# Expert phase: second matmul, bias-and-gate step and scatter-add handed over per 128-slot block instead of per tile

A Trainium2 kernel in raw Bass, reviewed for correctness before it was run.

## The reference

~~~python
import numpy as np
import jax
import jax.numpy as jnp
def _softmax(x, axis=-1):
    return jax.nn.softmax(x, axis=axis)
def _gelu(x):
    return jax.nn.gelu(x, approximate=True)
def _silu(x):
    return jax.nn.silu(x)
def _sigmoid(x):
    return jax.nn.sigmoid(x)
def _layernorm(x, axis=-1, eps=1e-05):
    m = jnp.mean(x, axis=axis, keepdims=True)
    v = jnp.var(x, axis=axis, keepdims=True)
    return (x - m) / jnp.sqrt(v + eps)
def _scatter_add(tgt, idx, src, axis=0):
    return tgt.at[idx].add(src)
def _segment_sum(src, seg, n):
    return jax.ops.segment_sum(src, seg, n)
kernel_name = 'mk_flamingo_gated_d1_seqx_r4_1dc17b'
def setup_inputs(seed: int=0):
    np.random.seed(seed)
    _w = jnp.asarray
    def _rec_inputs():
        import jax
        import jax.numpy as jnp
        _rk = jax.random.key(seed)
        x = -0.0002928 + 1 * jax.random.normal(jax.random.fold_in(_rk, 1), (4, 1024, 256), jnp.float32)
        _lenS = 1024 - jax.random.randint(jax.random.fold_in(_rk, 7), (4,), 0, max(1, 1024 // 4) + 1, jnp.int32)
        _lenS2 = 77 - jax.random.randint(jax.random.fold_in(_rk, 8), (4,), 0, max(1, 77 // 4) + 1, jnp.int32)
        _ctx_1024P = jax.random.normal(jax.random.fold_in(_rk, 11), (4, 16, 256), jnp.float32)
        _ctx_1024c = jax.random.dirichlet(jax.random.fold_in(_rk, 511), 0.3 * jnp.ones((16,), jnp.float32), (4, 77))
        _ctx_1024t = jnp.einsum('bsk,bkd->bsd', _ctx_1024c, _ctx_1024P)
        _ctx_1024t = _ctx_1024t * jax.lax.rsqrt(jnp.mean(jnp.square(_ctx_1024t)) + 1e-12) * 0.953939
        ctx_1024 = -1.39393e-06 + 0.999914 * (_ctx_1024t + 0.3 * jax.random.normal(jax.random.fold_in(_rk, 611), (4, 77, 256), jnp.float32))
        _g = jax.random.normal(jax.random.fold_in(_rk, 9001), (2, 1), jnp.float32)
        _g = jnp.sign(_g) * jnp.maximum(jnp.abs(_g), 1.0) + (_g == 0) * 1.0
        g_xattn = _g[0]
        g_ffn = _g[1]
        return (x, ctx_1024, g_xattn, g_ffn)
    x, ctx_1024, g_xattn, g_ffn = _rec_inputs()
    def _L0_xattn_setup():
        import jax, jax.numpy as jnp
        import numpy as np
        import math
        HEADS = 16
        D_MODEL = 256
        D_K = D_MODEL // HEADS
        key = jax.random.key(seed)
        ks = jax.random.split(key, 11)
        B, S = (2, 512)
        s = 1.0 / math.sqrt(D_MODEL)
        return {'q': jax.random.normal(ks[0], (B, S, D_MODEL), jnp.float32), 'k': jax.random.normal(ks[1], (B, S, D_MODEL), jnp.float32), 'v': jax.random.normal(ks[2], (B, S, D_MODEL), jnp.float32), 'Wq': jax.random.normal(ks[3], (D_MODEL, D_MODEL), jnp.float32) * s, 'bq': jax.random.normal(ks[4], (D_MODEL,), jnp.float32) * s, 'Wk': jax.random.normal(ks[5], (D_MODEL, D_MODEL), jnp.float32) * s, 'bk': jax.random.normal(ks[6], (D_MODEL,), jnp.float32) * s, 'Wv': jax.random.normal(ks[7], (D_MODEL, D_MODEL), jnp.float32) * s, 'bv': jax.random.normal(ks[8], (D_MODEL,), jnp.float32) * s, 'Wo': jax.random.normal(ks[9], (D_MODEL, D_MODEL), jnp.float32) * s, 'bo': jax.random.normal(ks[10], (D_MODEL,), jnp.float32) * s}
    _L0_xattn_all = _L0_xattn_setup()
    _L0_xattn_in = {k: v for k, v in _L0_xattn_all.items() if k in ('Wq', 'bq', 'Wk', 'bk', 'Wv', 'bv', 'Wo', 'bo')}
    del _L0_xattn_all
    def _L0_ffn_setup():
        import jax, jax.numpy as jnp
        import numpy as np
        EMBED_DIM = 256
        HIDDEN_DIM = 1024
        NUM_EXPERTS = 8
        TOP_K = 2
        key = jax.random.key(seed)
        ks = jax.random.split(key, 4)
        std1 = float(np.sqrt(2.0 / EMBED_DIM))
        std2 = float(np.sqrt(2.0 / HIDDEN_DIM))
        x = jax.random.normal(ks[0], (1, 512, EMBED_DIM), dtype=jnp.float32)
        w_router = jax.random.normal(ks[1], (EMBED_DIM, NUM_EXPERTS), dtype=jnp.float32) * 0.02
        w1 = jax.random.normal(ks[2], (NUM_EXPERTS, EMBED_DIM, HIDDEN_DIM), dtype=jnp.float32) * std1
        b1 = jnp.zeros((NUM_EXPERTS, HIDDEN_DIM), dtype=jnp.float32)
        w2 = jax.random.normal(ks[3], (NUM_EXPERTS, HIDDEN_DIM, EMBED_DIM), dtype=jnp.float32) * std2
        b2 = jnp.zeros((NUM_EXPERTS, EMBED_DIM), dtype=jnp.float32)
        return {'x': x, 'w_router': w_router, 'w1': w1, 'b1': b1, 'w2': w2, 'b2': b2}
    _L0_ffn_all = _L0_ffn_setup()
    _L0_ffn_in = {k: v for k, v in _L0_ffn_all.items() if k in ('w_router', 'w1', 'b1', 'w2', 'b2')}
    del _L0_ffn_all
    return {'x': x, 'ctx_1024': ctx_1024, 'g_xattn': g_xattn, 'g_ffn': g_ffn, 'L0_xattn_Wq': _L0_xattn_in['Wq'], 'L0_xattn_bq': _L0_xattn_in['bq'], 'L0_xattn_Wk': _L0_xattn_in['Wk'], 'L0_xattn_bk': _L0_xattn_in['bk'], 'L0_xattn_Wv': _L0_xattn_in['Wv'], 'L0_xattn_bv': _L0_xattn_in['bv'], 'L0_xattn_Wo': _L0_xattn_in['Wo'], 'L0_xattn_bo': _L0_xattn_in['bo'], 'L0_ffn_w_router': _L0_ffn_in['w_router'], 'L0_ffn_w1': _L0_ffn_in['w1'], 'L0_ffn_b1': _L0_ffn_in['b1'], 'L0_ffn_w2': _L0_ffn_in['w2'], 'L0_ffn_b2': _L0_ffn_in['b2']}
def reference(x, ctx_1024, g_xattn, g_ffn, L0_xattn_Wq, L0_xattn_bq, L0_xattn_Wk, L0_xattn_bk, L0_xattn_Wv, L0_xattn_bv, L0_xattn_Wo, L0_xattn_bo, L0_ffn_w_router, L0_ffn_w1, L0_ffn_b1, L0_ffn_w2, L0_ffn_b2):
    import jax
    import jax.numpy as jnp
    def _L0_xattn_ref(q, k, v, Wq, bq, Wk, bk, Wv, bv, Wo, bo):
        import jax, jax.numpy as jnp
        import numpy as np
        import math
        HEADS = 16
        D_MODEL = 256
        D_K = D_MODEL // HEADS
        B, S, _ = q.shape
        def proj(x, W, b):
            y = x @ W.T + b
            return y.reshape(B, -1, HEADS, D_K).transpose(0, 2, 1, 3)
        qh, kh, vh = (proj(q, Wq, bq), proj(k, Wk, bk), proj(v, Wv, bv))
        scores = jnp.abs(jnp.einsum('bhsd,bhtd->bhst', qh, kh) / math.sqrt(D_K))
        attn = jax.nn.softmax(scores, axis=-1)
        out = jnp.einsum('bhst,bhtd->bhsd', attn, vh)
        concat = out.transpose(0, 2, 1, 3).reshape(B, S, D_MODEL)
        return concat @ Wo.T + bo
    def _L0_ffn_ref(x, w_router, w1, b1, w2, b2):
        import jax, jax.numpy as jnp
        import numpy as np
        EMBED_DIM = 256
        HIDDEN_DIM = 1024
        NUM_EXPERTS = 8
        TOP_K = 2
        orig_shape = x.shape
        xf = x.reshape(-1, EMBED_DIM)
        logits = xf @ w_router
        probs = jax.nn.softmax(logits, axis=-1)
        topk_w, topk_idx = jax.lax.top_k(probs, TOP_K)
        mask = jax.nn.one_hot(topk_idx, NUM_EXPERTS, dtype=xf.dtype)
        weights = jnp.sum(topk_w[..., None] * mask, axis=1)
        h = jnp.einsum('te,ieh->tih', xf, w1) + b1
        h = jax.nn.gelu(h)
        out = jnp.einsum('tih,ihe->tie', h, w2) + b2
        out = jnp.sum(out * weights[..., None], axis=1)
        return out.reshape(orig_shape)
    x = x + jnp.tanh(g_xattn[0]) * _L0_xattn_ref(_layernorm(x, axis=-1), ctx_1024, ctx_1024, L0_xattn_Wq, L0_xattn_bq, L0_xattn_Wk, L0_xattn_bk, L0_xattn_Wv, L0_xattn_bv, L0_xattn_Wo, L0_xattn_bo)
    x = x + jnp.tanh(g_ffn[0]) * _L0_ffn_ref(_layernorm(x, axis=-1), L0_ffn_w_router, L0_ffn_w1, L0_ffn_b1, L0_ffn_w2, L0_ffn_b2)
    return x
_drawn_inputs = setup_inputs
def setup_inputs(seed=0):
    import zlib
    import numpy as np
    out = dict(_drawn_inputs(seed))
    spreads = {'L0_ffn_b1': (0.0, 0.376), 'L0_ffn_b2': (0.0, 0.384)}
    factors = {}
    for name, (base, spread) in spreads.items():
        noise = np.random.default_rng([zlib.crc32(name.encode()), seed]).standard_normal(out[name].shape)
        drawn = base * np.exp(spread * noise) if base else spread * noise
        out[name] = jnp.asarray(drawn.astype(out[name].dtype))
    for name, factor in factors.items():
        out[name] = (out[name] * factor).astype(out[name].dtype)
    return out
~~~

## The kernel before

This version passed the check below.

Parts that the change does not touch are left out, as marked.

~~~python
from contextlib import ExitStack
import concourse.bass as bass
from concourse import mybir
F32 = mybir.dt.float32
F16 = mybir.dt.float16
BF16 = mybir.dt.bfloat16
I32 = mybir.dt.int32
U32 = mybir.dt.uint32
ALU = mybir.AluOpType
ACT = mybir.ActivationFunctionType
AX = mybir.AxisListType
P = 128
BATCH, SEQ, D = 4, 1024, 256
KEYS = 77
HEADS = 16
DH = D // HEADS
E = 8
HID = 1024
TOKENS = BATCH * SEQ
LN_EPS = 1e-5
KC = D // P
HC = HID // P
PAIR = 2 * P
PAIRS = TOKENS // PAIR
PAIRS_PER_BATCH = SEQ // PAIR
HALF_HEADS = HEADS // KC
SCORES = HEADS * KEYS
QUAD = 4 * KEYS
PCH = -(-SCORES // P)
VW = DH + 1
POOL_PIECES = 4
EARLY_PIECES = 13
LATE_PIECES = 17
VCOLS = 3 * VW
SLOTS = 256
SB = SLOTS // P
MAX_TILES = TOKENS * 2 // SLOTS + E - 1
FULL_TILES = MAX_TILES - 2 * (E - 1)
RUNS = 2 * E
REGION = TOKENS + SLOTS
ROUTED = E * REGION + SLOTS
ROW = D + E + 1
W_SCALE = 64.0
# ... lines 44 to 68 left out
def ready(eng, sem, item, per=1, part=None):
# ... lines 70 to 72 left out
    eng.wait_ge(sem, value)
def settled(eng, sem, item, per=1, part=None):
    ready(eng, sem, item, per, part)
    eng.nop(nofuse=True)
# ... lines 77 to 94 left out
def setup_phase(nc, t, k):
    banks = k.banks
    with ExitStack() as ctx:
        def sb(name, shape, dt=F32):
            return ctx.enter_context(nc.sbuf_tensor(name, shape, dt))
        def sem(name):
            return ctx.enter_context(nc.semaphore(name))
# ... lines 102 to 131 left out
        def spread_keys(eng, half, out, c, batches):
            for b in batches:
                eng.tensor_tensor(
                    out[:, b, c * HALF_HEADS * KEYS:(c + 1) * HALF_HEADS * KEYS].rearrange("p (h k) -> p h k", k=KEYS),
                    half[:, c, b * KEYS:(b + 1) * KEYS].unsqueeze(1).to_broadcast([P, HALF_HEADS, KEYS]),
                    head_mask[:].unsqueeze(2).to_broadcast([P, HALF_HEADS, KEYS]),
                    ALU.mult).then_inc(spread, 1)
        POOL_BATCHES = BATCH // 2
        with nc.Block() as block:
# ... lines 141 to 177 left out
            def _(pool):
# ... lines 179 to 205 left out
                pool.wait_ge(k.stats1, 4)
                pool.tensor_scalar(k.var_eps[:, 0], k.mv[:, 0, :, 1:2], LN_EPS, None, ALU.add).then_inc(k.factors1, 1)
                pool.wait_ge(k.factors1, 1)
                pool.tensor_tensor(k.rstd[:, 0], k.var_eps[:, 0],
# ... lines 210 to 218 left out
            def _(dve):
# ... lines 220 to 224 left out
                dve.wait_ge(consts, 4)
                dve.tensor_scalar(k.region_of[:], k.expert_no[:], float(REGION), None, ALU.mult).then_inc(consts, 1)
                def copy_turned(i):
                    dve.wait_ge(wt_done, i + 1)
                    dve.tensor_copy(turned[i][:].rearrange("p c o -> p (c o)"), banks[:, 4 + i, :]).then_inc(wt_sb, 1)
                def key_low_half(c):
                    dve.wait_ge(key_sb, c + 1)
                    dve.scalar_tensor_tensor(key_lo[:, c], banks[:, c, 0:BATCH * KEYS],
                                             k.bias_t[:, n_bias + KC + c:n_bias + KC + c + 1], key_hi[:, c],
                                             ALU.add, ALU.subtract).then_inc(key_lo_sb, 1)
                for i in range(2):
                    copy_turned(i)
# ... lines 237 to 245 left out
                for tile in range(2):
                    dve.tensor_scalar(k.x_norm[:, tile], k.x_in[:, 0, tile], k.mv[:, 0, tile, 0:1],
                                      k.rstd[:, 0, tile, 0:1], ALU.subtract, ALU.mult).then_inc(k.norm1, 1)
                key_low_half(1)
                copy_turned(2)
# ... lines 251 to 261 left out
                for c in range(KC):
                    dve.scalar_tensor_tensor(k.q_lo[:, 0, c], banks[:, 2, c * PAIR:(c + 1) * PAIR],
                                             k.bias_t[:, n_bias + c:n_bias + c + 1], k.q_hi[:, 0, c],
                                             ALU.add, ALU.subtract).then_inc(k.q_lo_sb, 1)
                dve.wait_ge(tanh_sb, 1)
                dve.wait_ge(ld_bo, 16)
                dve.tensor_scalar(k.gated_bo[:], bo_b[:], k.gates[:, 0:1], None, ALU.mult).then_inc(consts, 1)
            @block.tensor
            def _(pe):
# ... lines 271 to 321 left out
def attention_phase(nc, t, k, out, routed):
    S, A, B, C, DB = k.banks[:, 0:4], k.banks[:, 4], k.banks[:, 5], k.banks[:, 6], k.banks[:, 7]
    n_bias = E * HC
    HALF_LAYER = KC * HID // 2
    NT = MAX_TILES + 1
    x_rows = t["x"].rearrange("b s d -> (b s) d").rearrange("(j t p) d -> j p t d", t=2, p=P)
    out_rows = out[0:TOKENS, :].rearrange("(j t p) d -> j p t d", t=2, p=P)
    with ExitStack() as ctx:
        def sb(name, shape, dt=F32):
            return ctx.enter_context(nc.sbuf_tensor(name, shape, dt))
        def sem(name):
            return ctx.enter_context(nc.semaphore(name))
# ... lines 334 to 387 left out
        FACTOR_OPS = (2, 4)
        ROUTER_OPS = 12
        PLACE_OPS = 5
        count_ps, plan_consts, plan = (sem(n) for n in ("count_ps", "plan_consts", "plan"))
        PLAN_OPS = 20
# ... lines 393 to 399 left out
        with nc.Block() as block:
            @block.sync
            def _(sp):
                place_values(sp, k, value_pieces()[EARLY_PIECES:LATE_PIECES], k.v_placed[0])
                def step(m, par):
# ... lines 405 to 418 left out
                    if exists(j):
                        ready(sp, x2_sb, j)
                        sp.dma_start(out_rows[bass.ds(j, 1)].rearrange("a p t d -> p (a t) d"), x_res[:, pj])\
                            .then_inc(x2_st[pj], 16)
                    j, mj, pj = item(m, par, 0)
                    if exists(j):
                        ready(sp, norm2, j - 2, 2)
                        ready(sp, x2_st[pj], mj - 1, 16)
                        sp.dma_start(x_res[:, pj], x_rows[bass.ds(j, 1)].rearrange("a p t d -> p (a t) d"))\
                            .then_inc(x_res_ld[pj], 16)
                    if isinstance(j, int) and j == 0:
# ... lines 430 to 442 left out
            def _(pool):
                def norm_factors(n, stat, factors, used, j):
                    ready(pool, used, j - 1, 2)
                    settled(pool, stat, j, 4)
                    pool.tensor_scalar(var_eps[:, n], mv[:, n, :, 1:2], LN_EPS, None, ALU.add)\
                        .then_inc(factors, 1)
                    if n == 1:
                        pool.tensor_scalar(neg_mean[:], mv[:, n, :, 0:1], -1.0, None, ALU.mult)\
                            .then_inc(factors, 1)
                    ready(pool, factors, j, FACTOR_OPS[n], FACTOR_OPS[n] // 2)
                    pool.tensor_tensor(rstd[:, n], var_eps[:, n],
                                       k.minus_half[:].unsqueeze(2).to_broadcast([P, 2, 1]), ALU.pow)\
                        .then_inc(factors, 1)
                    if n == 1:
                        ready(pool, factors, j, 4, 3)
                        pool.tensor_tensor(offset[:], neg_mean[:], rstd[:, n], ALU.mult).then_inc(factors, 1)
                def step(m, par):
                    j, mj, pj = item(m, par, -2)
# ... lines 461 to 463 left out
                    if exists(j):
                        ready(pool, router, j, ROUTER_OPS)
                        pool.tensor_tensor(weighed[:], mask[:], share[:].unsqueeze(3).to_broadcast([P, 2, 2, E]),
                                           ALU.mult).then_inc(row_sb, 1)
                        pool.tensor_copy(row[:, pj, :, ROW - 1:ROW].bitcast(I32),
                                         k.token_no[:, bass.ds(2 * j, 2)].unsqueeze(2)).then_inc(row_sb, 1)
                        ready(pool, row_sb, j, 3, 1)
                        pool.tensor_tensor(row[:, pj, :, D:D + E], weighed[:, :, 0], weighed[:, :, 1], ALU.add)\
                            .then_inc(row_sb, 1)
                    j, mj, pj = item(m, par, -3)
                    if exists(j):
                        ready(pool, row_sb, j, 3)
                        settled(pool, places, j, PLACE_OPS, 4)
                        for tile in range(2):
                            for choice in range(2):
                                pool.indirect_dma_start(
                                    routed[:, :], bass.IndirectOffsetOnAxis(ap=pos[:, pj, tile, choice:choice + 1], axis=0),
                                    row[:, pj, tile], None).then_inc(scat[pj], 16)
                    j, mj, pj = item(m, par, 2)
# ... lines 483 to 485 left out
                    if exists(j):
                        ready(pool, x_res_ld[pj], mj, 16)
                        pool.tensor_tensor(x_res[:, pj], x_res[:, pj],
                                           k.gated_bo[:].unsqueeze(1).to_broadcast([P, 2, D]), ALU.add)\
                            .then_inc(res_bo, 1)
                    if converted(m, par):
# ... lines 492 to 603 left out
            def _(dve):
# ... lines 605 to 609 left out
                def shift_scores(j, tile):
                    ready(dve, top_sb, j, 2, tile + 1)
                    dve.tensor_tensor(heads_of(tile), heads_of(tile),
                                      top[:, tile].unsqueeze(2).to_broadcast([P, HEADS, KEYS]),
                                      ALU.subtract).then_inc(shift_sb, 1)
                values = DB[:, 0:HEADS * VW].rearrange("p (h w) -> p h w", w=VW)
# ... lines 616 to 618 left out
                def normalise_attn(j, tile):
                    ready(dve, den_sb, j, 2, tile + 1)
                    ready(dve, ot_ps, j - 1)
                    dve.tensor_tensor(attn[:, tile].rearrange("p (h d) -> p h d", d=DH), values[:, :, 0:DH],
                                      den[:, tile].unsqueeze(2).to_broadcast([P, HEADS, DH]), ALU.mult)\
                        .then_inc(attn_sb, 1)
                def statistics(n, stat, x, j, tile):
# ... lines 626 to 628 left out
                def aggregate(n, stat, factors, j):
                    ready(dve, factors, j - 1, FACTOR_OPS[n])
                    settled(dve, stat, j, 4, 2)
                    for tile in range(2):
                        dve.bn_aggr(mv[:, n, tile], stats[:, n, tile]).then_inc(stat, 1)
                def scale_weights(layer, half):
                    ready(dve, stage_ld[half], layer, 16)
                    dve.tensor_scalar(stage[:, half], stage[:, half], W_SCALE, None, ALU.mult).then_inc(w_scaled, 1)
                def route(j, part, wait=None):
                    if part == 1:
# ... lines 639 to 641 left out
                    if wait:
                        (settled if part in (2, 5) else ready)(dve, router, j, ROUTER_OPS, wait)
                    if part == 1:
                        dve.tensor_copy(logits[:].rearrange("p t e -> p (t e)"), C[:, 0:2 * E]).then_inc(router, 1)
# ... lines 646 to 648 left out
                    if part == 4:
                        dve.tensor_tensor(l_shift[:], best[:], best[:, :, 0:1].to_broadcast([P, 2, E]), ALU.subtract)\
                            .then_inc(router, 1)
                    if part == 5:
# ... lines 653 to 656 left out
                    if part == 8:
                        ready(dve, row_sb, j - 1, 3)
                        dve.tensor_tensor(mask[:], k.expert_no[:].unsqueeze(1).unsqueeze(1).to_broadcast([P, 2, 2, E]),
                                          best_f[:].unsqueeze(3).to_broadcast([P, 2, 2, E]), ALU.is_equal)\
                            .then_inc(router, 1)
                    if part == 9:
                        dve.tensor_tensor(chosen[:], mask[:, :, 0], mask[:, :, 1], ALU.add).then_inc(router, 1)
                    if part == 10:
                        dve.tensor_reduce(l_sum[:], l_exp[:], AX.X, ALU.add).then_inc(router, 1)
                    if part == 11:
                        dve.reciprocal(l_rec[:], l_sum[:]).then_inc(router, 1)
                    if part == 12:
                        dve.tensor_tensor(share[:], l_exp[:, :, 0:2], l_rec[:].unsqueeze(2).to_broadcast([P, 2, 2]),
                                          ALU.mult).then_inc(router, 1)
                def step(m, par):
                    here, last, before_last, placed_pair = (
# ... lines 673 to 678 left out
                    if placed_pair:
                        ready(dve, rank_ps, i3)
                        dve.tensor_tensor(place[:], C[:, 0:2 * E].rearrange("p (t e) -> p t e", e=E),
                                          k.region_of[:].unsqueeze(1).to_broadcast([P, 2, E]), ALU.add)\
                            .then_inc(places, 1)
                        dve.tensor_tensor(k.seen[:], k.seen[:], chosen[:, 0], ALU.add).then_inc(places, 1)
                        ready(dve, places, i3, PLACE_OPS, 1)
                        dve.tensor_tensor(placed[:], mask[:], place[:].unsqueeze(2).to_broadcast([P, 2, 2, E]),
                                          ALU.mult).then_inc(places, 1)
                        ready(dve, places, i3, PLACE_OPS, 3)
                        with nc.allow_low_precision(reason="whole numbers below 2**24"):
                            dve.tensor_reduce(pos[:, 1 - par], placed[:], AX.X, ALU.add).then_inc(places, 1)
                        dve.tensor_tensor(k.seen[:], k.seen[:], chosen[:, 1], ALU.add).then_inc(places, 1)
                    if here:
                        top_scores(i0, 0)
# ... lines 694 to 702 left out
                    if next_pair:
                        ready(dve, q_sb, n1, KC)
                        for c in range(KC):
                            dve.scalar_tensor_tensor(q_lo[:, 1 - par, c], C[:, c * PAIR:(c + 1) * PAIR],
                                                     k.bias_t[:, n_bias + c:n_bias + c + 1], q_hi[:, 1 - par, c],
                                                     ALU.add, ALU.subtract).then_inc(q_lo_sb, 1)
                    if last:
                        normalise_attn(i1, 1)
                    if coming:
                        ready(dve, factors1, n2, FACTOR_OPS[0])
                        ready(dve, xt_ps, n2 - 1)
                        for tile in range(2):
                            dve.tensor_scalar(x_norm[:, tile], x_coming[:, tile], mv[:, 0, tile, 0:1],
                                              rstd[:, 0, tile, 0:1], ALU.subtract, ALU.mult).then_inc(norm1, 1)
                    if staged(m, par):
                        scale_weights(2 * m + par, 1)
# ... lines 719 to 729 left out
                    if last:
                        ready(dve, wo_ps, i1)
                        ready(dve, res_bo, i1)
                        dve.scalar_tensor_tensor(x_last.rearrange("p t d -> p (t d)"), C, k.gates[:, 0:1],
                                                 x_last.rearrange("p t d -> p (t d)"), ALU.mult, ALU.add)\
                            .then_inc(x2_sb, 1)
                    if before_last:
# ... lines 737 to 759 left out
                dve.wait_ge(xt_ps, PAIRS)
                dve.tensor_tensor(upto, k.tile_no[:, 0:RUNS].unsqueeze(2).to_broadcast([P, RUNS, RUNS]),
                                  k.tile_no[:, 0:RUNS].unsqueeze(1).to_broadcast([P, RUNS, RUNS]), ALU.is_ge)\
                    .then_inc(plan_consts, 1)
                dve.tensor_scalar(packed_row[:], k.tile_no[:], float(SLOTS), None, ALU.mult).then_inc(plan_consts, 1)
                dve.tensor_copy(run_base[:, 0:E], k.region_of[:]).then_inc(plan_consts, 1)
                dve.memset(run_base[:, RUNS:RUNS + 1], float(E * REGION)).then_inc(plan_consts, 1)
                dve.wait_ge(count_ps, 1)
                dve.tensor_tensor(k.pad_at[:], C[:, 0:E], k.region_of[:], ALU.add).then_inc(plan, 1)
                dve.tensor_copy(count_i[:, 0], C[:, 0:E]).then_inc(plan, 1)
                dve.tensor_scalar(count_i[:, 1], C[:, 0:E], float(SLOTS - 1), None, ALU.add).then_inc(plan, 1)
                done(3)
                dve.tensor_scalar(tiles_i[:], count_i[:], SLOTS.bit_length() - 1, None, ALU.logical_shift_right)\
# ... lines 773 to 778 left out
                dve.scalar_tensor_tensor(run_base[:, E:RUNS], run_length[:, 0], float(SLOTS), k.region_of[:],
                                         ALU.mult, ALU.add).then_inc(plan, 1)
                done(6)
                dve.tensor_tensor(upto_runs, upto, lengths.unsqueeze(1).to_broadcast([P, RUNS, RUNS]), ALU.mult)\
                    .then_inc(plan, 1)
                done(7)
                dve.tensor_tensor(jump[:], run_base[:, 1:RUNS + 1], run_base[:, 0:RUNS], ALU.subtract)\
                    .then_inc(plan, 1)
                done(8)
                dve.tensor_reduce(run_end[:], upto_runs, AX.X, ALU.add).then_inc(plan, 1)
                done(9)
                dve.scalar_tensor_tensor(skip[:], lengths, -float(SLOTS), jump[:], ALU.mult, ALU.add)\
                    .then_inc(plan, 1)
                done(10)
                dve.wait_ge(pt_ps, 3 * 2 * PAIRS)
                dve.tensor_tensor(past, k.tile_no[:].unsqueeze(2).to_broadcast([P, NT, RUNS]),
                                  run_end[:].unsqueeze(1).to_broadcast([P, NT, RUNS]), ALU.is_ge).then_inc(plan, 1)
                done(12)
                dve.tensor_tensor(past_skip, past, skip[:].unsqueeze(1).to_broadcast([P, NT, RUNS]), ALU.mult)\
                    .then_inc(plan, 1)
                dve.tensor_reduce(run_of[:], past, AX.X, ALU.add).then_inc(plan, 1)
                done(13)
                dve.tensor_reduce(skipped[:], past_skip, AX.X, ALU.add).then_inc(plan, 1)
                done(14)
                dve.tensor_scalar(late[:], run_of[:], float(E), -float(E), ALU.is_ge, ALU.mult).then_inc(plan, 1)
                done(15)
                dve.tensor_tensor(row_f[:], packed_row[:], skipped[:], ALU.add).then_inc(plan, 1)
                done(16)
                dve.tensor_tensor(expert_f[:], run_of[:], late[:], ALU.add).then_inc(plan, 1)
                done(17)
                dve.tensor_scalar(k.row_of[:], row_f[:], float(E * REGION), None, ALU.min).then_inc(plan, 1)
# ... lines 810 to 818 left out
            def _(pe):
                def scores(m, par, tile):
# ... lines 821 to 824 left out
                    for q in range(4):
                        c = q // 2
                        for n, (rows, keys) in enumerate(((q_hi, k.keys_hi), (q_hi, k.keys_lo), (q_lo, k.keys_hi))):
                            mm = pe.matmul(S[:, q, 0:QUAD], rows[:, pj, c, tile * P:(tile + 1) * P],
                                           keys[:, bass.ds(b, 1), q * QUAD:(q + 1) * QUAD].rearrange("p a n -> p (a n)"),
                                           start=(n == 0), stop=(n == 2))
                    mm.then_inc(score_ps, 1)
# ... lines 832 to 840 left out
                def values(m, par, shift, tile):
# ... lines 842 to 845 left out
                    for c in range(PCH):
# ... lines 847 to 849 left out
                        mm = pe.matmul(DB[:, first * VW:(first + n) * VW], prob_t[0:r, c, :],
                                       k.v_rows[0:r, bass.ds(b, 1), c, 0:n * VW].rearrange("p a n -> p (a n)"),
                                       start=(c == 0), stop=(c == PCH - 1), skip_group_check=True)
                    mm.then_inc(av_ps, 1)
# ... lines 854 to 945 left out
LOOP_TILES = range(4, MAX_TILES - 3 - (MAX_TILES - 3) % 2)
FULL_TILES_LOADED = 4
# ... lines 948 to 958 left out
def expert_phase(nc, t, k, out, routed):
    S, A = k.banks[:, 0:4], k.banks[:, 4]
    Y = [k.banks[:, 6], k.banks[:, 7]]
    BANKS = 4
    PER = HC // BANKS
    with ExitStack() as ctx:
        def sb(name, shape, dt=F32):
            return ctx.enter_context(nc.sbuf_tensor(name, shape, dt))
        def sem(name):
            return ctx.enter_context(nc.semaphore(name))
        meta = sb("meta", [P, 2, SB, E + 1])
        x_hi = sb("x_hi", [P, KC, SLOTS], F16)
        x_lo = sb("x_lo", [P, KC, SLOTS], F16)
        hid = sb("hid", [P, HC, SLOTS])
        h_hi = sb("h_hi", [P, 2, HC, SLOTS], F16)
        h_lo = sb("h_lo", [P, 2, HC, SLOTS], F16)
        y = sb("y", [P, 2, SB, D])
        b2_b = sb("b2_b", [P, E, D])
        b2_ld = sem("b2_ld")
        x_row, row_ld = k.x_row, k.row_ld
        added = [sem(f"added{i}") for i in range(2)]
        xt_done, x_hi_sb, x_lo_sb = sem("xt_done"), sem("x_hi_sb"), sem("x_lo_sb")
        hid_ps, hid_sb, h_hi_sb, h_lo_sb = (sem(n) for n in ("hid_ps", "hid_sb", "h_hi_sb", "h_lo_sb"))
        y_ps, y_bias, y_sb, meta_sb = (sem(n) for n in ("y_ps", "y_bias", "y_sb", "meta_sb"))
        def expert(eng, tile):
            return eng.value_load(k.expert_of[0:1, bass.ds(tile, 1)], min_val=0, max_val=E - 1)
        with nc.Block() as block:
            @block.sync
            def _(sp):
                def step(m, par):
                    j, mj, pj = item(m, par, 2)
                    if isinstance(j, int) and j == FULL_TILES_LOADED:
                        sp.wait_ge(k.pads, 16 * (E + 1))
                    if tile_exists(j) and tile_exists(j - 2):
                        ready(sp, xt_done, j - 2)
                        ready(sp, meta_sb, j - 2)
                        load_rows(sp, k, routed, j, pj)
                    if isinstance(m, int) and 2 * m + par == -1:
                        sp.dma_start(b2_b[:].rearrange("p e d -> p (e d)"),
                                     t["L0_ffn_b2"].rearrange("e d -> (e d)").partition_broadcast(P)).then_inc(b2_ld, 16)
                    if isinstance(m, int) and 2 * m + par == 0:
                        for e in range(E):
                            at = sp.value_load(k.pad_at[0:1, e:e + 1], min_val=0, max_val=E * REGION - SLOTS)
                            sp.dma_start(routed[bass.ds(at, SLOTS), :].rearrange("(t p) r -> p t r", p=P),
                                         k.pad_rows[:]).then_inc(k.pads, 16)
                tile_pipeline(sp, step)
            @block.gpsimd
            def _(pool):
                def step(m, par):
                    j, mj, pj = item(m, par, -2)
                    if tile_exists(j):
                        ready(pool, y_sb, j, SB)
                        settled(pool, added[1 - pj], mj - (pj == 0), 16 * SB)
                        for b in range(SB):
                            pool.indirect_dma_start(
                                out[:, :], bass.IndirectOffsetOnAxis(ap=meta[:, pj, b, E:E + 1].bitcast(U32), axis=0),
                                y[:, pj, b], None, compute_op=ALU.add).then_inc(added[pj], 16)
                    j, mj, pj = item(m, par, 0)
                    if tile_exists(j):
                        ready(pool, added[pj], mj - 1, 16 * SB)
                        ready(pool, y_sb, j - 2, SB)
                        settled(pool, row_ld[pj], mj, 16)
                        pool.tensor_copy(meta[:, pj], x_row[:, pj, :, D:ROW]).then_inc(meta_sb, 1)
                tile_pipeline(pool, step)
                for i in range(2):
                    pool.wait_ge(added[i], 16 * SB * ((MAX_TILES + 1 - i) // 2))
            @block.scalar
            def _(act):
                def step(m, par):
                    j, mj, pj = item(m, par, 0)
                    if tile_exists(j):
                        e = expert(act, j)
                        for q in range(BANKS):
                            ready(act, hid_ps, j, BANKS, q + 1)
                            ready(act, h_lo_sb, j - 1, BANKS, q + 1)
                            for c in range(q * PER, (q + 1) * PER):
                                ins = act.activation(hid[:, c], S[:, q, c % PER * SLOTS:(c % PER + 1) * SLOTS],
                                                     ACT.Gelu_apprx_tanh, bias=k.bias_t[:, bass.ds(e * HC + c, 1)],
                                                     scale=1.0 / W_SCALE)
                            ins.then_inc(hid_sb, 1)
                    j, mj, pj = item(m, par, 1)
                    if tile_exists(j):
                        ready(act, xt_done, j)
                        ready(act, hid_ps, j - 1, BANKS)
                        ready(act, x_lo_sb, j - 1)
                        act.activation(x_hi[:].rearrange("p c n -> p (c n)"), A, ACT.Copy).then_inc(x_hi_sb, 1)
                tile_pipeline(act, step)
            @block.vector
            def _(dve):
                def step(m, par):
                    j, mj, pj = item(m, par, 0)
                    if tile_exists(j):
                        for q in range(BANKS):
                            part = slice(q * PER, (q + 1) * PER)
                            ready(dve, hid_sb, j, BANKS, q + 1)
                            ready(dve, y_ps, j - 2)
                            dve.tensor_copy(h_hi[:, pj, part], hid[:, part]).then_inc(h_hi_sb, 1)
                            ready(dve, h_hi_sb, j, BANKS, q + 1)
                            dve.tensor_tensor(h_lo[:, pj, part], hid[:, part], h_hi[:, pj, part], ALU.subtract)\
                                .then_inc(h_lo_sb, 1)
                    j, mj, pj = item(m, par, 1)
                    if tile_exists(j):
                        ready(dve, x_hi_sb, j)
                        dve.tensor_tensor(x_lo[:].rearrange("p c n -> p (c n)"), A,
                                          x_hi[:].rearrange("p c n -> p (c n)"), ALU.subtract).then_inc(x_lo_sb, 1)
                    j, mj, pj = item(m, par, -1)
                    if tile_exists(j):
                        e = expert(dve, j)
                        ready(dve, y_ps, j)
                        if isinstance(j, int) and j == 0:
                            dve.wait_ge(b2_ld, 16)
                        ready(dve, added[pj], mj - 1, 16 * SB)
                        dve.scalar_tensor_tensor(y[:, pj], Y[pj].rearrange("p (b d) -> p b d", d=D), 1.0 / W_SCALE,
                                                 b2_b[:, bass.ds(e, 1), :].to_broadcast([P, SB, D]),
                                                 ALU.mult, ALU.add)\
                            .then_inc(y_bias, 1)
                        ready(dve, y_bias, j)
                        ready(dve, meta_sb, j)
                        for b in range(SB):
                            dve.tensor_scalar(y[:, pj, b], y[:, pj, b],
                                              meta[:, pj, b, bass.ds(e, 1)], k.gates[:, 1:2],
                                              ALU.mult, ALU.mult).then_inc(y_sb, 1)
                tile_pipeline(dve, step)
            @block.tensor
            def _(pe):
                def step(m, par):
                    j, mj, pj = item(m, par, 0)
                    if tile_exists(j):
                        e = expert(pe, j)
                        ready(pe, x_lo_sb, j)
                        for q in range(BANKS):
                            ready(pe, hid_sb, j - 1, BANKS, q + 1)
                            for c in range(q * PER, (q + 1) * PER):
                                n = 0
                                for i in range(KC):
                                    for w, x in ((k.w1_hi, x_hi), (k.w1_hi, x_lo), (k.w1_lo, x_hi)):
                                        mm = pe.matmul(
                                            S[:, q, c % PER * SLOTS:(c % PER + 1) * SLOTS],
                                            w[:, bass.ds(e, 1), i, c * P:(c + 1) * P].rearrange("p a n -> p (a n)"),
                                            x[:, i], start=(n == 0), stop=(n == 3 * KC - 1))
                                        n += 1
                            mm.then_inc(hid_ps, 1)
                    j, mj, pj = item(m, par, 1)
                    if tile_exists(j):
                        ready(pe, row_ld[pj], mj, 16)
                        ready(pe, x_lo_sb, j - 1)
                        for i in range(KC):
                            for b in range(SB):
                                mm = pe.transpose(A[:, i * SLOTS + b * P:i * SLOTS + (b + 1) * P],
                                                  x_row[:, pj, b, i * P:(i + 1) * P], k.ident[:])
                        mm.then_inc(xt_done, 1)
                    j, mj, pj = item(m, par, -1)
                    if tile_exists(j):
                        e = expert(pe, j)
                        ready(pe, h_lo_sb, j, BANKS)
                        ready(pe, y_bias, j - 2)
                        for b in range(SB):
                            n = 0
                            for c in range(HC):
                                for h, w in ((h_hi, k.w2_hi), (h_hi, k.w2_lo), (h_lo, k.w2_hi)):
                                    mm = pe.matmul(Y[pj][:, b * D:(b + 1) * D], h[:, pj, c, b * P:(b + 1) * P],
                                                   w[:, bass.ds(e, 1), c, :].rearrange("p a n -> p (a n)"),
                                                   start=(n == 0), stop=(n == 3 * HC - 1))
                                    n += 1
                        mm.then_inc(y_ps, 1)
                tile_pipeline(pe, step)
class Kept:
    pass
def load_rows(sp, k, routed, tile, par):
    at = sp.value_load(k.row_of[0:1, bass.ds(tile, 1)], min_val=0, max_val=E * REGION)
    sp.dma_start(k.x_row[:, par], routed[bass.ds(at, SLOTS), :].rearrange("(t p) r -> p t r", p=P))\
        .then_inc(k.row_ld[par], 16)
def gated_cross_attention_and_experts(nc, t, out):
    k = Kept()
    with ExitStack() as ctx:
        def sb(name, shape, dt=F32):
            return ctx.enter_context(nc.sbuf_tensor(name, shape, dt))
        k.banks = ctx.enter_context(nc.psum_tensor("banks", [P, 8, 512], F32))
        k.w1_hi, k.w1_lo = (sb(n, [P, E, KC, HID], F16) for n in ("w1_hi", "w1_lo"))
        k.w2_hi, k.w2_lo = (sb(n, [P, E, HC, D], F16) for n in ("w2_hi", "w2_lo"))
        k.ident = sb("ident", [P, P])
        k.ones = sb("ones", [P, P], BF16)
        k.before = sb("before", [P, P], BF16)
        k.bias_t = sb("bias_t", [P, E * HC + 3 * KC])
        k.gates = sb("gates", [P, 2])
        k.expert_no = sb("expert_no", [P, E])
        k.tile_no = sb("tile_no", [P, MAX_TILES + 1])
        k.region_of = sb("region_of", [P, E])
        k.seen = sb("seen", [P, E], BF16)
        k.pad_rows = sb("pad_rows", [P, SB, ROW])
        k.row = sb("row", [P, 2, 2, ROW])
        k.pos = sb("pos", [P, 2, 2, 2], U32)
        k.pad_at = sb("pad_at", [P, E], I32)
        k.expert_of = sb("expert_of", [P, MAX_TILES + 1], I32)
        k.row_of = sb("row_of", [P, MAX_TILES + 1], I32)
        k.x_row = sb("x_row", [P, 2, SB, ROW])
        k.row_ld = [ctx.enter_context(nc.semaphore(f"row_ld{i}")) for i in range(2)]
        k.pads = ctx.enter_context(nc.semaphore("pads"))
        k.scat = [ctx.enter_context(nc.semaphore(f"scat{i}")) for i in range(2)]
        k.x_in_ld = [ctx.enter_context(nc.semaphore(f"x_in_ld{i}")) for i in range(2)]
        k.v_placed = [ctx.enter_context(nc.semaphore(f"v_placed{i}")) for i in range(2)]
        routed = nc.dram_tensor("routed", [ROUTED, ROW], F32, kind="Internal").ap()
        with ExitStack() as attn_ctx:
            def sba(name, shape, dt=F32):
                return attn_ctx.enter_context(nc.sbuf_tensor(name, shape, dt))
            k.wq_t, k.wo_t = (k.x_row[:].rearrange("p i b r -> p (i b r)")[:, i * KC * D:(i + 1) * KC * D].rearrange(
                "p (c n) -> p c n", c=KC) for i in range(2))
            k.keys_hi, k.keys_lo = (sba(n, [P, BATCH, SCORES], F16) for n in ("keys_hi", "keys_lo"))
            k.v_rows = sba("v_rows", [P, BATCH, PCH, VCOLS])
            k.w_router = sba("w_router", [P, KC, E])
# ... lines 1169 to 1180 left out
            k.stats1, k.factors1, k.norm1, k.xt_ps, k.xt_sb, k.q_ps, k.q_sb, k.q_lo_sb = (
                attn_ctx.enter_context(nc.semaphore(n))
# ... lines 1183 to 1186 left out
_INS = ["x", "ctx_1024", "g_xattn", "g_ffn", "L0_xattn_Wq", "L0_xattn_bq", "L0_xattn_Wk", "L0_xattn_bk",
        "L0_xattn_Wv", "L0_xattn_bv", "L0_xattn_Wo", "L0_xattn_bo", "L0_ffn_w_router", "L0_ffn_w1", "L0_ffn_b1",
        "L0_ffn_w2", "L0_ffn_b2"]
def kernel(**inputs):
# ... lines 1191 to 1196 left out
    for name in _INS:
        a = _np.ascontiguousarray(inputs[name])
        arrays[f"in_{name}_dram"] = a
        args[name] = nc.dram_tensor(f"in_{name}_dram", a.shape, _mybir.dt.from_np(a.dtype), kind="ExternalInput").ap()
    out = nc.dram_tensor("out_0_dram", (TOKENS + SLOTS, D), F32, kind="ExternalOutput").ap()
# ... lines 1202 to 1205 left out
~~~

## The change

The change splits the tail of each expert tile into its SB = 2 blocks of 128 slots. TensorE signals `y_ps` after each block's accumulation. VectorE adds bias and applies the gate to that block at once, and GpSimd issues that block's accumulating scatter as soon as its `y_sb` increment arrives. The aim is to overlap the first block's evacuation and scatter with the second block's matmuls, with semaphore counts rescaled from one to SB per tile.

~~~diff
--- before.py
+++ after.py
@@ -1006,11 +1006,11 @@
             def _(pool):
                 def step(m, par):
                     j, mj, pj = item(m, par, -2)
                     if tile_exists(j):
-                        ready(pool, y_sb, j, SB)
                         settled(pool, added[1 - pj], mj - (pj == 0), 16 * SB)
                         for b in range(SB):
+                            settled(pool, y_sb, j, SB, b + 1)
                             pool.indirect_dma_start(
                                 out[:, :], bass.IndirectOffsetOnAxis(ap=meta[:, pj, b, E:E + 1].bitcast(U32), axis=0),
                                 y[:, pj, b], None, compute_op=ALU.add).then_inc(added[pj], 16)
                     j, mj, pj = item(m, par, 0)
@@ -1050,9 +1050,9 @@
                     if tile_exists(j):
                         for q in range(BANKS):
                             part = slice(q * PER, (q + 1) * PER)
                             ready(dve, hid_sb, j, BANKS, q + 1)
-                            ready(dve, y_ps, j - 2)
+                            ready(dve, y_ps, j - 2, SB)
                             dve.tensor_copy(h_hi[:, pj, part], hid[:, part]).then_inc(h_hi_sb, 1)
                             ready(dve, h_hi_sb, j, BANKS, q + 1)
                             dve.tensor_tensor(h_lo[:, pj, part], hid[:, part], h_hi[:, pj, part], ALU.subtract)\
                                 .then_inc(h_lo_sb, 1)
@@ -1063,19 +1063,18 @@
                                           x_hi[:].rearrange("p c n -> p (c n)"), ALU.subtract).then_inc(x_lo_sb, 1)
                     j, mj, pj = item(m, par, -1)
                     if tile_exists(j):
                         e = expert(dve, j)
-                        ready(dve, y_ps, j)
                         if isinstance(j, int) and j == 0:
                             dve.wait_ge(b2_ld, 16)
                         ready(dve, added[pj], mj - 1, 16 * SB)
-                        dve.scalar_tensor_tensor(y[:, pj], Y[pj].rearrange("p (b d) -> p b d", d=D), 1.0 / W_SCALE,
-                                                 b2_b[:, bass.ds(e, 1), :].to_broadcast([P, SB, D]),
-                                                 ALU.mult, ALU.add)\
-                            .then_inc(y_bias, 1)
-                        ready(dve, y_bias, j)
                         ready(dve, meta_sb, j)
                         for b in range(SB):
+                            ready(dve, y_ps, j, SB, b + 1)
+                            dve.scalar_tensor_tensor(y[:, pj, b], Y[pj][:, b * D:(b + 1) * D], 1.0 / W_SCALE,
+                                                     b2_b[:, bass.ds(e, 1), :].rearrange("p a d -> p (a d)"),
+                                                     ALU.mult, ALU.add).then_inc(y_bias, 1)
+                            ready(dve, y_bias, j, SB, b + 1)
                             dve.tensor_scalar(y[:, pj, b], y[:, pj, b],
                                               meta[:, pj, b, bass.ds(e, 1)], k.gates[:, 1:2],
                                               ALU.mult, ALU.mult).then_inc(y_sb, 1)
                 tile_pipeline(dve, step)
@@ -1110,18 +1109,18 @@
                     j, mj, pj = item(m, par, -1)
                     if tile_exists(j):
                         e = expert(pe, j)
                         ready(pe, h_lo_sb, j, BANKS)
-                        ready(pe, y_bias, j - 2)
+                        ready(pe, y_bias, j - 2, SB)
                         for b in range(SB):
                             n = 0
                             for c in range(HC):
                                 for h, w in ((h_hi, k.w2_hi), (h_hi, k.w2_lo), (h_lo, k.w2_hi)):
                                     mm = pe.matmul(Y[pj][:, b * D:(b + 1) * D], h[:, pj, c, b * P:(b + 1) * P],
                                                    w[:, bass.ds(e, 1), c, :].rearrange("p a n -> p (a n)"),
                                                    start=(n == 0), stop=(n == 3 * HC - 1))
                                     n += 1
-                        mm.then_inc(y_ps, 1)
+                            mm.then_inc(y_ps, 1)
                 tile_pipeline(pe, step)
 class Kept:
     pass
 def load_rows(sp, k, routed, tile, par):
~~~

## The check

The check is the build for the chip, then a run in the instruction-level simulator with its race detector on. The run must end, and the outputs must be finite and agree with the reference within bounds. The ways it can end:

A. it passes
B. a data race: two accesses to the same memory (SBUF, PSUM or DRAM) that nothing orders, a PSUM bank conflict among them
C. a semaphore race: a wait that different increments can meet, or an increment or clear that is not ordered with a wait and can change what the wait sees
D. deadlock or hang: instructions wait on each other for ever, whether the build finds the cycle, the simulator stops, or the run times out
E. NaN or inf turns up in an output or on the way
F. wrong values: finite, but they differ from the reference by more than the check allows
G. a read of memory that was never written or still holds another tile's data, or an access out of bounds
H. the build refuses the kernel: no space, an operand or instruction that the hardware rules do not allow, or a check of the builder such as low-precision accumulation
I. the chip stops the program with an error

## The review, before the run

**PSUM banks of Y (highest risk).** `Y = [k.banks[:, 6], k.banks[:, 7]]`, and `banks` is `[P, 8, 512]` F32. Each `Y[pj]` is therefore exactly one 2 KiB bank. Both blocks of a tile lie in it: b = 0 uses columns 0:256 and b = 1 uses columns 256:512, on all 128 partitions.

Before the change, `mm.then_inc(y_ps, 1)` came after both blocks, so VectorE touched the bank only when TensorE had left it. Now the increment is inside the `b` loop. VectorE waits `ready(dve, y_ps, j, SB, b + 1)`, so for b = 0 it proceeds at 2j + 1. It then reads `Y[pj][:, 0:256]` with `scalar_tensor_tensor`.

TensorE has no wait between its blocks. After signalling block 0 it streams the 3·HC = 24 matmuls of block 1 into columns 256:512 of the same bank. Its only guard, `ready(pe, y_bias, j - 2, SB)`, concerns the tile two earlier. Nothing orders VectorE's read of block 0 against TensorE's writes of block 1.

The columns are disjoint, but the Trainium skill's PSUM page says that two engines on one bank and 32-partition quadrant collide whatever the column, and that guards must go by bank.

The overlap is not a corner case. Block 1 takes 24 matmuls of 256 columns, about 2.6 µs at the warm clock. VectorE's read is 256 elements, under half a microsecond. In its step VectorE has only the short `h_hi`, `h_lo` and `x_lo` work before this wait. It will usually be waiting there when block 0 is signalled, so the read falls inside block 1's stream.

The rest of the kernel respects banks:
- `hid_ps` is signalled per bank of S.
- A is handed over whole by `xt_done`, `x_hi_sb` and `x_lo_sb`.
- The attention phase waits for all KC of `q_sb` before VectorE reads C.

**Accumulation bits.** Block 1's `start=(n == 0)` clears bits over the bank but not data. Block 0 is already finished, so its values survive.

**Semaphore counts.** `y_ps` now rises 2 per tile, and both of its waits use SB. The `h_hi` reuse wait `ready(dve, y_ps, j - 2, SB)` still needs both blocks. `y_bias` rises 2 per tile, with waits `(j, SB, b + 1)` on VectorE and `(j - 2, SB)` on TensorE. `y_sb` was already SB per tile. At most 39 tiles give 78 increments. No consumer in the shown code was left on the old count.

**y in SBUF.** VectorE still waits `ready(dve, added[pj], mj - 1, 16 * SB)` before rewriting either block. Each scatter waits for its own block's `y_sb`, and VectorE then writes only the other block. Safe.

**meta.** VectorE waits `meta_sb` before the loop. GpSimd's refill waits for `added[pj]` and for all of `y_sb` of tile j − 2. Safe.

**DRAM accumulate.** The wait `settled(pool, added[1 - pj], ...)` still keeps successive tiles apart. The two scatters of a tile were already in flight together before, on different slots. Safe.

**Deadlock.** Moving the `meta_sb` wait ahead of `y_ps` adds no cycle. The meta copy of tile j waits only on the row load and on older tiles. TensorE's block 1 waits on nothing new.

**Shapes and numerics.** The three operands of `scalar_tensor_tensor` are all [128, 256]. The `bass.ds(e, 1)` slice with `rearrange` follows the weight operands' pattern. The arithmetic per element is unchanged.

The place to trust least is the per-block `y_ps` increment together with VectorE's read of `Y[pj][:, b * D:(b + 1) * D]`.

Chances: A 6%, B 88%, C 1%, D 1%, E 0.5%, F 1%, G 0.5%, H 1%, I 1%.

Forecast: B

## The result

The version failed with a data race.

~~~text
PsumBankConflict: PSUM bank conflict (core 0): DVE READ(banks) and the earlier PE WRITE(banks) both use PSUM bank 6, partitions 0-31, and nothing orders them: the earlier instruction is PE instruction #1679 and engine DVE is only synchronized with PE instructions through #1658. Two engines may not access one 2048-byte PSUM bank within the same 32-partition quadrant at the same time, reads included and whether or not their bytes overlap (here partitions 0-127 on PE and 0-127 on DVE): the bank is one single-ported RAM per partition and the hardware does not arbitrate. On trn2 the NEFF runs to completion and NRT reports TRAINIUM_NC_ERROR_TYPE_PSUM_COLLISION (NRT_EXEC_COMPLETED_WITH_ERR, code 1004), a colliding read can return corrupted data and a colliding Activation or DVE write is mostly dropped; measured for every pairing of a PE write, an Activation read or write and a DVE read or write in one block, clean across quadrants and across banks. Order the two with a semaphore wait, or put them on different banks. (neuron-cc's scheduler fences such pairs, in a pass concourse does not run; Tile serializes the accesses to each PSUM bank.)
Prior Instruction I-5978 :  PE Matmult out=[dt.float32@banks_set+3328:[[4096, 128], [1, 256]]] in=[dt.float16@w2_hi_set:R[PE_tmp_5940][[16384, 128], [1, 256]], dt.float16@h_lo_set+1664:[[4096, 128], [1, 128]]] start_tensor_calc=False stop_tensor_calc=False tile_size=(128, 128) tile_position=(0, 0) 
Current Instruction I-4930 : DVE TensorScalarPtr out=[dt.float32@y_set:[[1024, 128], [1, 256]]] in=[dt.float32@banks_set+3072:[[4096, 128], [1, 256]], 0.015625, dt.float32@b2_b_set:R[DVE_tmp_4935][[2048, 128], [1, 256]]] op0=AluOpType.mult reverse0=False op1=AluOpType.add reverse1=False apply_transpose=False is_tensor_scalar_addr=False is_scalar_tensor_tensor=True is_tensor_tensor_scan=False negate_second_output=False  update:S[y_bias]++1
~~~

## The repair

A later version passed the same check. Against the failing version:

~~~diff
--- before.py
+++ after.py
@@ -1045,37 +1045,37 @@
                 tile_pipeline(act, step)
             @block.vector
             def _(dve):
                 def step(m, par):
                     j, mj, pj = item(m, par, 0)
                     if tile_exists(j):
                         for q in range(BANKS):
                             part = slice(q * PER, (q + 1) * PER)
                             ready(dve, hid_sb, j, BANKS, q + 1)
-                            ready(dve, y_ps, j - 2, SB)
+                            ready(dve, y_ps, j - 2)
                             dve.tensor_copy(h_hi[:, pj, part], hid[:, part]).then_inc(h_hi_sb, 1)
                             ready(dve, h_hi_sb, j, BANKS, q + 1)
                             dve.tensor_tensor(h_lo[:, pj, part], hid[:, part], h_hi[:, pj, part], ALU.subtract)\
                                 .then_inc(h_lo_sb, 1)
                     j, mj, pj = item(m, par, 1)
                     if tile_exists(j):
                         ready(dve, x_hi_sb, j)
                         dve.tensor_tensor(x_lo[:].rearrange("p c n -> p (c n)"), A,
                                           x_hi[:].rearrange("p c n -> p (c n)"), ALU.subtract).then_inc(x_lo_sb, 1)
                     j, mj, pj = item(m, par, -1)
                     if tile_exists(j):
                         e = expert(dve, j)
+                        ready(dve, y_ps, j)
                         if isinstance(j, int) and j == 0:
                             dve.wait_ge(b2_ld, 16)
                         ready(dve, added[pj], mj - 1, 16 * SB)
                         ready(dve, meta_sb, j)
                         for b in range(SB):
-                            ready(dve, y_ps, j, SB, b + 1)
                             dve.scalar_tensor_tensor(y[:, pj, b], Y[pj][:, b * D:(b + 1) * D], 1.0 / W_SCALE,
                                                      b2_b[:, bass.ds(e, 1), :].rearrange("p a d -> p (a d)"),
                                                      ALU.mult, ALU.add).then_inc(y_bias, 1)
                             ready(dve, y_bias, j, SB, b + 1)
                             dve.tensor_scalar(y[:, pj, b], y[:, pj, b],
                                               meta[:, pj, b, bass.ds(e, 1)], k.gates[:, 1:2],
                                               ALU.mult, ALU.mult).then_inc(y_sb, 1)
                 tile_pipeline(dve, step)
             @block.tensor
@@ -1113,19 +1113,19 @@
                         ready(pe, y_bias, j - 2, SB)
                         for b in range(SB):
                             n = 0
                             for c in range(HC):
                                 for h, w in ((h_hi, k.w2_hi), (h_hi, k.w2_lo), (h_lo, k.w2_hi)):
                                     mm = pe.matmul(Y[pj][:, b * D:(b + 1) * D], h[:, pj, c, b * P:(b + 1) * P],
                                                    w[:, bass.ds(e, 1), c, :].rearrange("p a n -> p (a n)"),
                                                    start=(n == 0), stop=(n == 3 * HC - 1))
                                     n += 1
-                            mm.then_inc(y_ps, 1)
+                        mm.then_inc(y_ps, 1)
                 tile_pipeline(pe, step)
 class Kept:
     pass
 def load_rows(sp, k, routed, tile, par):
     at = sp.value_load(k.row_of[0:1, bass.ds(tile, 1)], min_val=0, max_val=E * REGION)
     sp.dma_start(k.x_row[:, par], routed[bass.ds(at, SLOTS), :].rearrange("(t p) r -> p t r", p=P))\
         .then_inc(k.row_ld[par], 16)
 def gated_cross_attention_and_experts(nc, t, out):
     k = Kept()
~~~

## Which parts matter

Each of these was run through the same check:

- only the part of the repair at lines 1122 to 1122 (from `mm.then_inc(y_ps, 1)`) of the failing version: deadlocked ("DeadlockException: Deadlock detected! / simulate(): machine quiescent with 6 timeline(s) still parked — deadlock: /   core 0 I-3861: parked on SemWait { wait: SyncWait { sync_type: semaphore, id: 192, ant_name: Some("meta_sb"), wait_mode: sem_ge_imm, wait_value: Some(4), wait_reg: None }, receive_overhead_ns: 0 }")
- the repair without its part at lines 1054 to 1054 (from `ready(dve, y_ps, j - 2, SB)`) of the failing version: deadlocked ("DeadlockException: Deadlock detected! / simulate(): machine quiescent with 7 timeline(s) still parked — deadlock: /   core 0 I-4008: parked on SemWait { wait: SyncWait { sync_type: semaphore, id: 191, ant_name: Some("y_sb"), wait_mode: sem_ge_reg, wait_value: None, wait_reg: Some("Pool_tmp_4005") }, receive_overhead_ns: 8 }")
- the repair without its part at lines 1072 to 1072 (from `ready(dve, y_ps, j, SB, b + 1)`) of the failing version: deadlocked ("DeadlockException: Deadlock detected! / simulate(): machine quiescent with 6 timeline(s) still parked — deadlock: /   core 0 I-3861: parked on SemWait { wait: SyncWait { sync_type: semaphore, id: 192, ant_name: Some("meta_sb"), wait_mode: sem_ge_imm, wait_value: Some(4), wait_reg: None }, receive_overhead_ns: 0 }")
- only the part of the repair at lines 1054 to 1054 (from `ready(dve, y_ps, j - 2, SB)`) of the failing version: failed with a data race, as before
- only the part of the repair at lines 1067 to 1067 (from `if isinstance(j, int) and j == 0:`) of the failing version: failed with a data race, as before
- only the part of the repair at lines 1072 to 1072 (from `ready(dve, y_ps, j, SB, b + 1)`) of the failing version: failed with a data race, as before

## Why

**The fault.** `Y = [k.banks[:, 6], k.banks[:, 7]]` gives each tile parity one bank, and both blocks of a tile lie in it: columns 0:256 and 256:512 on all 128 partitions. The change moves `mm.then_inc(y_ps, 1)` into the `b` loop and lets VectorE wait with `ready(dve, y_ps, j, SB, b + 1)`. For b = 0 that wait is met by block 0's last matmul. TensorE then goes straight on with block 1, and no wait stands between its blocks. VectorE's read of block 0 and TensorE's writes of block 1 are therefore unordered in one bank.

**The message, decoded.**
- VectorE reads `banks_set+3072`, which is 6 × 512: bank 6, column 0, block 0.
- TensorE writes `banks_set+3328`, column 256 of the same bank: block 1.
- The matmul's operand `h_lo_set+1664` is 6 × 256 + 128, so parity 0, c = 6, b = 1. It is the third product for that c, hence n = 20, the 21st matmul of block 1.
- VectorE is synchronized through #1658, and #1679 is 21 instructions later. That fits #1658 being block 0's last matmul, the one that carries the increment.

The bytes are disjoint. The conflict is about the bank.

**What the repair does.** `y_ps` rises once per tile again, and `ready(dve, y_ps, j)` stands before the block loop. VectorE reads the bank only after all 48 matmuls of the tile. TensorE next writes that bank for tile j + 2, behind `ready(pe, y_bias, j - 2, SB)`, which needs both reads. This cures the race; it does not merely quiet the checker.

**What the part runs show.** The steps below take the left-out `ready` to wait for item × per + part, and `item(m, par, n)` to run n tiles ahead.
- The increment alone (1122) deadlocks, because the waits still count two per tile. In code order VectorE's step does h of tile s, then x_lo of s + 1, then y of s − 1. For tile 1, b = 1 it waits for 4, which now comes from TensorE's second matmul of tile 3. Before that matmul TensorE must run the first matmul of tile 4, which needs x_lo of tile 4 from a VectorE step not yet reached. GpSimd then waits for tile 1's `y_sb`, so tile 3's meta copy does not run. That agrees with the parked `meta_sb` wait of 4.
- Leaving out the removal at 1072 gives the same deadlock message, by the same count.
- Leaving out 1054 deadlocks otherwise. Before writing h of tile 3, VectorE waits for `y_ps` at 4. That needs tile 3's second matmul, which needs that same h.
- 1054, 1067 or 1072 alone still race. With two increments per tile, the added `ready(dve, y_ps, j)` asks for only j + 1, which is no stronger than the existing in-loop wait.

So the late increment and VectorE's whole-tile wait together remove the race, while 1054 only keeps the counts consistent. The repair without 1122, and without 1067, was not run. The repair leaves alone GpSimd's per-block `y_sb` waits, the `y_bias` counts and the split `scalar_tensor_tensor`; the passing version contains them.

A smaller edit would keep two increments and make the in-loop wait `ready(dve, y_ps, j, SB)` (not run).

The report does not say which tile it met, nor whether the two accesses overlapped in simulated time.

## On a chip

Yes, if the read and the writes overlap in time: by the Trainium skill's PSUM page, a TensorE write and a VectorE read on one bank and quadrant are not arbitrated. The run then ends with status 1004 and the read can return wrong data, which here would go into `y` and the scattered output. How often they would overlap in this kernel is not shown.

## The review in hindsight

The review was right and named the pair that the tool reported. The deciding step was to turn `Y = [k.banks[:, 6], k.banks[:, 7]]` into one 2 KiB bank holding both blocks, and then to see that TensorE's guard for that bank, `ready(pe, y_bias, j - 2, SB)`, concerns an older tile.

One supporting claim went further than the evidence: VectorE "will usually be waiting there when block 0 is signalled". The reported partner is the 21st of block 1's 24 matmuls, which neither confirms nor excludes that timing. The forecast did not need it, since the missing order is enough.

## What to carry to other kernels

When a hand-over is cut from a whole PSUM tile into column blocks, check whether the blocks share a 2 KiB bank. If they do, each read has to be ordered against the writer's work on the other blocks as well (here, by waiting for the last block), since disjoint columns do not separate two engines within a bank and quadrant. When the number of increments per item changes, change every wait on that semaphore with it: two of the part runs above deadlocked on a single wait left at the old scale.
